# A change to a kernel

A Trainium2 kernel in raw Bass. Each change is traced through the code before it is run; then its result is given, and at the end why.

## The inputs

From the reference program:

~~~python
kernel_name = 'mk_adaln_d2_jaxref_r8_4b4669'
~~~

The reference program's inputs, by name, type and shape:

~~~text
L0_attn_x: float32 [16, 256, 128]
L0_attn_w_q: float32 [128, 1024]
L0_attn_w_kv: float32 [128, 1024]
L0_attn_w_o: float32 [1024, 128]
L0_attn_k_weights: float32 [1, 16, 1, 64]
L0_ffn_norm_weight: float32 [128]
L0_ffn_router_w: float32 [8, 128]
L0_ffn_router_b: float32 [8]
L0_ffn_fc1_w: float32 [8, 512, 128]
L0_ffn_fc1_b: float32 [8, 512]
L0_ffn_fc2_w: float32 [8, 128, 512]
L0_ffn_fc2_b: float32 [8, 128]
L0_c: float32 [16, 128]
L0_wmod: float32 [128, 768]
L1_attn_Wq: float32 [8, 16, 128, 64]
L1_attn_bq: float32 [8, 16, 64]
L1_attn_Wk: float32 [8, 16, 128, 64]
L1_attn_bk: float32 [8, 16, 64]
L1_attn_Wv: float32 [8, 16, 128, 64]
L1_attn_bv: float32 [8, 16, 64]
L1_attn_Wo: float32 [8, 1024, 128]
L1_attn_bo: float32 [8, 128]
L1_attn_ln1_s: float32 [8, 128]
L1_attn_ln1_b: float32 [8, 128]
L1_attn_W1: float32 [8, 128, 512]
L1_attn_b1: float32 [8, 512]
L1_attn_W2: float32 [8, 512, 128]
L1_attn_b2: float32 [8, 128]
L1_attn_ln2_s: float32 [8, 128]
L1_attn_ln2_b: float32 [8, 128]
L1_ffn_Wg: float32 [128, 8]
L1_ffn_We: float32 [8, 128, 128]
L1_ffn_be: float32 [8, 128]
L1_c: float32 [16, 128]
L1_wmod: float32 [128, 768]
~~~

## The kernel

This version passes the check below. Parts that the changes do not touch are left out, as marked.

~~~python
from contextlib import ExitStack
import numpy as np
import concourse.bass as bass
from concourse import mybir
F32 = mybir.dt.float32
F32R = mybir.dt.float32r
BF16 = mybir.dt.bfloat16
I32 = mybir.dt.int32
U32 = mybir.dt.uint32
ALU = mybir.AluOpType
ACT = mybir.ActivationFunctionType
AX = mybir.AxisListType
P = 128
BATCH, SEQ, D = 16, 256, 128
TOKENS = BATCH * SEQ
TILES = TOKENS // P
HEADS, VAL = 16, 64
CH = HEADS * VAL
NC = CH // P
LAYERS = 8
FF = 512
NF = FF // P
EXPERTS = 8
CAP = TOKENS // EXPERTS
MASKED = -1.0e6
MOD_EPS = 1e-5
SA, CA, GA, SB, CB, GB = range(6)
# ... lines 28 to 133 left out
def causal_attention_phase(nc, sem, d, g):
    with ExitStack() as ctx:
        sb = lambda n, s, t=F32: ctx.enter_context(nc.sbuf_tensor(n, s, t))
        ps = lambda n, s: ctx.enter_context(nc.psum_tensor(n, s, F32))
# ... lines 138 to 163 left out
        turn = [ps(f"a_turn{i}", [P, 512]) for i in range(2)]
# ... lines 165 to 192 left out
        def _(act):
# ... lines 194 to 196 left out
            def modulate(b):
                act.wait_ge(c["h_filled"], b + 2)
                act.activation(h[:], misc[:, 0:SEQ], ACT.Identity, bias=g["mod"][:, 0, SA, bass.ds(b, 1)],
                               scale=g["mod"][:, 0, CA, bass.ds(b, 1)]).then_inc(c["h_ready"], 1)
            def drain_q(b, j):
                act.wait_ge(c["q_filled"], 4 * b + j + 2)
                for k in range(2):
                    last = act.activation(q_t[:, 2 * j + k, :], bank[j][:, k * SEQ:(k + 1) * SEQ], ACT.Copy,
                                          scale=g["kw"][:, 2 * j + k:2 * j + k + 1])
# ... lines 206 to 213 left out
            def heads(b, last_turn):
                for p in range(PAIRS + 1):
                    if p < PAIRS:
# ... lines 217 to 220 left out
                        for k in range(2):
                            act.activation(probs[:, s, k, 0:P], pair[s][:, k, 0:P], ACT.Exp,
                                           bias=negmax[:, p, k:k + 1])
# ... lines 224 to 254 left out
        def _(dve):
# ... lines 256 to 266 left out
            def normalise(b):
                dve.wait_ge(c["rstd_ready"], b + 2)
                for i in range(QT):
                    dve.tensor_scalar(xn[:, i, :], g["x"][:, bass.ds(b * QT + i, 1), :], moments[:, i, 0:1], rstd[:, i, :],
                                      ALU.subtract, ALU.mult).then_inc(c["xn_ready"], 1)
# ... lines 272 to 477 left out
def router_phase(nc, sem, d, g):
    with ExitStack() as ctx:
        sb = lambda n, s, t=F32: ctx.enter_context(nc.sbuf_tensor(n, s, t))
        ps = lambda n, s: ctx.enter_context(nc.psum_tensor(n, s, F32))
# ... lines 482 to 500 left out
        w_in, b_in, w_ready, bn_done, stats_ready, var_ready, rstd_ready = (
# ... lines 502 to 530 left out
        def _(act):
            def modulate(n, s):
                act.wait_ge(c["x_turned"], n + 2)
                for k in range(2):
                    cols = slice(k * SEQ, (k + 1) * SEQ)
                    act.activation(h_t[:, s, cols], turned_x[s][:, cols], ACT.Identity, bias=g["mod"][:, 0, SB, bass.ds(2 * n + k, 1)],
                                   scale=g["mod"][:, 0, CB, bass.ds(2 * n + k, 1)]).then_inc(c["h_ready"], 1)
            def turn(n, s, more):
                if more:
                    act.wait_ge(c["logits_filled"], n + 1)
                    modulate(n + 1, 1 - s)
                act.wait_ge(c["h_turned"], n + 2)
                act.wait_ge(c["ms_ready"], n + 1)
                act.wait_ge(c["squared"], GT * n + 1)
                for i in range(GT):
                    act.activation(square[:, i, :], turned_h[s][:, i, :], ACT.Square, scale=float(D) ** -0.5,
                                   accum_out=mean_sq[:, i, :]).then_inc(c["squared"], 1)
# ... lines 548 to 550 left out
        def _(dve):
# ... lines 552 to 554 left out
            def normalise(n, s):
                for i in range(GT):
                    dve.tensor_scalar(xn[:, s, i, :], g["x"][:, bass.ds(n * GT + i, 1), :], moments[:, bass.ds(n * GT + i, 1), 0:1],
                                      rstd[:, bass.ds(n * GT + i, 1)], ALU.subtract, ALU.mult).then_inc(c["xn_ready"], 1)
            def turn(n, s, more):
# ... lines 560 to 576 left out
        def _(pe):
# ... lines 578 to 582 left out
            def turn(n, s, more):
# ... lines 584 to 598 left out
def select_phase(nc, sem, d, g):
    with ExitStack() as ctx:
        sb = lambda n, s, t=F32: ctx.enter_context(nc.sbuf_tensor(n, s, t))
        ps = lambda n, s: ctx.enter_context(nc.psum_tensor(n, s, F32))
        ET = [P, EXPERTS, TILES]
        QB = CAP // P
        VALS = 5
# ... lines 606 to 610 left out
        before = sb("s_before", [P, P], BF16)
# ... lines 612 to 632 left out
        values = sb("s_values", [P, EXPERTS * TILES, QB, VALS], BF16)
# ... lines 634 to 645 left out
        step, prefixed, hot_ready, slotted, split_step = (sem("s_" + n) for n in "step prefixed hot_ready slotted split_step".split())
# ... lines 647 to 802 left out
def experts_phase(nc, sem, d, g):
    with ExitStack() as ctx:
        sb = lambda n, s, t=F32: ctx.enter_context(nc.sbuf_tensor(n, s, t))
        ps = lambda n, s: ctx.enter_context(nc.psum_tensor(n, s, F32))
        QB = CAP // P
        zeros = sb("e_zeros", [P, 8, D])
        bias = sb("e_bias", [LAYERS, 2 * CH])
# ... lines 810 to 814 left out
        w2 = sb("e_w2", [P, EXPERTS, NF, D])
# ... lines 816 to 822 left out
        hid = sb("e_hid", [P, 2, NF, CAP])
# ... lines 824 to 959 left out
def combine_phase(nc, sem, d, g):
    with ExitStack() as ctx:
# ... lines 962 to 981 left out
        def _(act):
            for b in range(BATCH):
                act.activation(diag[:, b, :], g["ident"][:], ACT.Copy, scale=g["mod"][:, 0, GB, b:b + 1]).then_inc(diag_ready, 1)
        @block.vector
        def _(dve):
            for q in range(QX):
                dve.wait_ge(loaded[q], 16)
                dve.wait_ge(gate_filled, q + 1)
                for t in range(8 * q, 8 * q + 8):
                    dve.scalar_tensor_tensor(term[:, t, :], total[:, t, :], g["inv_gates"][:, t:t + 1],
                                             gate[q][:, (t // 2) % 4, :], ALU.mult, ALU.mult).then_inc(term_ready, 1)
# ... lines 993 to 1002 left out
def stack_entry_phase(nc, sem, d, g):
    with ExitStack() as ctx:
        sb = lambda n, s, t=F32: ctx.enter_context(nc.sbuf_tensor(n, s, t))
        ps = lambda n, s: ctx.enter_context(nc.psum_tensor(n, s, F32))
# ... lines 1007 to 1014 left out
        xn_ready, x_turned, state_t_ready = (sem("n_" + n) for n in "xn_ready x_turned state_t_ready".split())
# ... lines 1016 to 1022 left out
        def _(act):
            for n in range(TURNS):
                act.wait_ge(x_turned, n + 1)
                for k in range(2):
                    cols = slice(k * SEQ, (k + 1) * SEQ)
                    last = act.activation(g["state_t"][:, n, cols], turned_x[n % 2][:, cols], ACT.Identity,
                                          bias=g["mod"][:, 1, SA, 2 * n + k:2 * n + k + 1],
                                          scale=g["mod"][:, 1, CA, 2 * n + k:2 * n + k + 1])
                last.then_inc(state_t_ready, 1)
            act.wait_ge(state_t_ready, TURNS)
        @block.vector
        def _(dve):
            tile_moments(dve, g["x"], stats, moments, bn_done, stats_ready)
            for n in range(TURNS):
# ... lines 1037 to 1039 left out
                for i in range(GT):
                    t = n * GT + i
                    dve.tensor_scalar(xn[:, n % 2, i, :], g["x"][:, t, :], moments[:, t, 0:1], rstd[:, t:t + 1],
                                      ALU.subtract, ALU.mult).then_inc(xn_ready, 1)
        @block.tensor
        def _(pe):
            for n in range(TURNS):
                pe.wait_ge(xn_ready, GT * n + GT)
                if n >= 2:
                    pe.wait_ge(state_t_ready, n - 1)
# ... lines 1050 to 1052 left out
def stack_phase(nc, sem, d, g):
    UNIT = 4 * P
    UNITS = LAYERS * (TOKENS // UNIT)
    PER = TOKENS // UNIT
    LN_EPS, Z_EPS, LEAST_SUM = 1e-6, 1e-6, 1e-30
    with ExitStack() as ctx:
        sb = lambda n, s, t=F32: ctx.enter_context(nc.sbuf_tensor(n, s, t))
        ps = lambda n, s: ctx.enter_context(nc.psum_tensor(n, s, F32))
# ... lines 1061 to 1063 left out
        raw_2 = sb("t_raw_2", [P, NF, D])
# ... lines 1065 to 1070 left out
        w2 = sb("t_w2", [P, NF, D])
# ... lines 1072 to 1082 left out
        sum_k = sb("t_sum_k", [P, 2, 2, NC])
        sum_kv = sb("t_sum_kv", [P, 2, 2, NC])
        z_scale = sb("t_z_scale", [P, 2, 2, NC])
# ... lines 1086 to 1092 left out
        y1 = sb("t_y1", [P, UNIT])
        x1 = sb("t_x1", [P, 2, UNIT])
        x1_hi = sb("t_x1_hi", [P, UNIT], F32R)
        x1_lo = sb("t_x1_lo", [P, UNIT], F32R)
        hid = sb("t_hid", [P, NF, UNIT])
        y2 = sb("t_y2", [P, UNIT])
# ... lines 1099 to 1108 left out
        m0 = ps("t_m0", [P, UNIT])
        m1 = ps("t_m1", [P, UNIT])
        names = ("k_filled k_exp k_ready q_filled q_exp q_less_one q_ready v_filled v_drained kv_step scale_ready kv_ready "
                 "ln_ready recip_ready att_ready o_filled y1_ready z1_ready z1_turned bn1_done stats1_ready var1_ready rstd1_ready "
                 "n1_ready n1_turned x1_ready x1_hi_ready x1_split w1_filled hid_ready w2_filled y2_ready z2_ready z2_turned "
                 "bn2_done stats2_ready var2_ready rstd2_ready n2_ready n2_turned state_t_ready x_hi_ready x_split "
                 "w_hi_ready w_ready b3_ready wo_ready w1_hi_ready w1_ready w2_ready "
                 "raw_w_in raw_b_in raw_o_in raw_1_in raw_2_in").split()
        c = {n: sem("t_" + n) for n in names}
        zeroed, const_in, free_seen = sem("t_zeroed"), sem("t_const_in"), sem("t_free_seen")
        block = ctx.enter_context(nc.Block())
        layer_of = lambda u: u >> 3
        place_of = lambda u: u & 7
        KV_STEPS = 4
        def run(eng, step):
            for t in range(4):
# ... lines 1125 to 1131 stand in the diff
            return 0 <= at - lag < UNITS
        def layer_in_range(u):
            layer = layer_of(u)
            if not isinstance(layer, int):
                layer = nc.s_assert_within(layer, 0, LAYERS - 1, skip_runtime_bounds_check_because="units end at 63")
            return layer
        @block.sync
        def _(sp):
            start_counters(sp, c.values())
            sp.sem_inc(c["state_t_ready"], PER)
# ... lines 1142 to 1144 left out
            with sp.Fori(0, LAYERS) as n:
                once, thrice = sp.snap(n + 1), sp.snap(3 * n + 1)
                sp.wait_ge(c["w_ready"], thrice)
                sp.sem_inc(free_seen, 1)
                sp.dma_start(raw_w[:, 0, :], d["wk"][bass.ds(n, 1), :, :].rearrange("a p c -> (a p) c")).then_inc(c["raw_w_in"], 16)
                sp.dma_start(raw_w[:, 1, :], d["wq"][bass.ds(n, 1), :, :].rearrange("a p c -> (a p) c")).then_inc(c["raw_w_in"], 16)
                sp.dma_start(raw_w[:, 2, :], d["wv"][bass.ds(n, 1), :, :].rearrange("a p c -> (a p) c")).then_inc(c["raw_w_in"], 16)
                sp.wait_ge(c["b3_ready"], once)
                sp.sem_inc(free_seen, 1)
                for kind in range(2):
                    for half in range(2):
                        row = 32 * (2 * kind + half)
                        sp.dma_start(raw_b[row:row + 3, :, :],
                                     g["bias_dram"][bass.ds(n, 1), :, kind * CH:(kind + 1) * CH]
# ... lines 1159 to 1161 left out
                sp.dma_start(raw_o[:], d["wo"][bass.ds(n, 1), :, :, :].rearrange("a p k c -> (a p) k c")).then_inc(c["raw_o_in"], 16)
                sp.wait_ge(c["w1_ready"], once)
                sp.sem_inc(free_seen, 1)
                sp.dma_start(raw_1[:], d["w1"][bass.ds(n, 1), :, :].rearrange("a p c -> (a p) c")).then_inc(c["raw_1_in"], 16)
                sp.wait_ge(c["w2_ready"], once)
                sp.sem_inc(free_seen, 1)
                sp.dma_start(raw_2[:], d["w2"][bass.ds(n, 1), :, :, :].rearrange("a p k c -> (a p) k c")).then_inc(c["raw_2_in"], 16)
        @block.tensor
        def _(pe):
            pe.wait_ge(zeroed, 6)
            ident = g["ident"][:]
            def biases(t, q):
                pe.wait_ge(c["k_ready"], 4 * t + q + 1)
                pe.wait_ge(c["q_ready"], 4 * t + q + 1)
                for kind, out in ((0, k_ps), (1, q_ps)):
                    for half in range(2):
                        rows = slice(32 * (2 * kind + half), 32 * (2 * kind + half) + 3)
                        pe.matmul(out[:, half * UNIT:(half + 1) * UNIT], b3[rows, q, :], ones_b[rows, :],
                                  start=True, stop=False, skip_group_check=True)
# ... lines 1181 to 1185 left out
            def keys(t, s, q):
                for half in range(2):
                    last = three_pass(k_ps[:, half * UNIT:(half + 1) * UNIT], 0, 2 * q + half, s, False)
                last.then_inc(c["k_filled"], 1)
            def queries(t, s, q):
                for half in range(2):
                    last = three_pass(q_ps[:, half * UNIT:(half + 1) * UNIT], 1, 2 * q + half, s, False)
                last.then_inc(c["q_filled"], 1)
            def values(t, s, q, half):
                pe.wait_ge(c["v_drained"], 8 * t + 2 * q + half + 1)
                three_pass(v_ps[:], 2, 2 * q + half, s, True).then_inc(c["v_filled"], 1)
            def project(u, s, q):
                pe.wait_ge(c["att_ready"], 4 * u + q + 2)
                if q == 0:
                    pe.wait_ge(c["y1_ready"], u + 1)
                    pe.wait_ge(c["wo_ready"], layer_of(u) + 2)
                for chunk in (2 * q, 2 * q + 1):
# ... lines 1203 to 1299 stand in the diff
            act.wait_ge(const_in, 32)
            def param(u, k):
# ... lines 1302 to 1308 stand in the diff
            def exp_keys(t, q):
                act.wait_ge(c["k_filled"], 4 * t + q + 2)
                act.activation(exp_k[:], k_ps[:], ACT.Exp, bias=-1.0).then_inc(c["k_exp"], 1)
            def exp_queries(t, q):
                act.wait_ge(c["q_filled"], 4 * t + q + 2)
                act.activation(exp_q[:], q_ps[:], ACT.Exp, bias=-1.0).then_inc(c["q_exp"], 1)
            def log_z(u, s, q):
                if q == 0:
                    act.wait_ge(c["scale_ready"], u + 2)
                act.wait_ge(c["att_ready"], 4 * u + q)
                for k in range(2):
                    for n in range(2):
                        chunk, cols = 2 * q + k, slice(n * SEQ, (n + 1) * SEQ)
                        last = act.activation(recip[:, q % 2, k * UNIT + n * SEQ:k * UNIT + (n + 1) * SEQ],
                                              feat_q[:, s, chunk, cols], ACT.Ln, bias=1.0,
                                              scale=z_scale[:, s, n, chunk:chunk + 1])
                last.then_inc(c["ln_ready"], 1)
# ... lines 1326 to 1382 stand in the diff
                    exp_queries(t, 3)
# ... lines 1384 to 1397 stand in the diff
            dve.wait_ge(const_in, 32)
            dve.wait_ge(zeroed, 6)
            def swap_bias(layer):
                dve.wait_ge(c["raw_b_in"], 64 * layer + 65)
                dve.tensor_copy(b3[:], raw_b[:]).then_inc(c["b3_ready"], 1)
            def swap(layer, k):
                dve.wait_ge(c["w_hi_ready"], 3 * layer + k + 2)
                dve.tensor_tensor(w_lo[:, k, :], raw_w[:, k, :], w_hi[:, k, :].bitcast(F32), ALU.subtract).then_inc(c["w_ready"], 1)
            def feature_k(t, s, q):
                dve.wait_ge(c["k_exp"], 4 * t + q + 2)
                if not isinstance(t, int) or 4 * t + q >= 1:
                    dve.wait_ge(c["v_drained"], 8 * t + 2 * q - 1)
                for k in range(2):
                    for n in range(2):
                        cols = slice(k * UNIT + n * SEQ, k * UNIT + (n + 1) * SEQ)
                        last = dve.scalar_tensor_tensor(feat_k[:, q % 2, cols], exp_k[:, cols], 1.0, k_ps[:, cols], ALU.min, ALU.max,
                                                        accum_out=sum_k[:, s, n, 2 * q + k:2 * q + k + 1])
                last.then_inc(c["k_ready"], 1)
            def values(t, s, q, k):
                if k == 0:
                    dve.wait_ge(c["k_ready"], 4 * t + q + 2)
                dve.wait_ge(c["v_filled"], 8 * t + 2 * q + k + 2)
                for n in range(2):
                    last = dve.tensor_tensor_reduce(junk[:, n, :], v_ps[:, n * SEQ:(n + 1) * SEQ],
# ... lines 1422 to 1432 stand in the diff
                dve.tensor_tensor(kv_all[:], sum_kv[:, s, :, :], kv_bias[:], ALU.add).then_inc(c["kv_step"], 1)
                dve.reciprocal(inv_sum[:], least[:]).then_inc(c["kv_step"], 1)
                dve.wait_ge(c["kv_step"], KV_STEPS * u + 5)
                dve.scalar_tensor_tensor(neg_mean[:, s, :, :], kv_all[:], -1.0, inv_sum[:], ALU.mult, ALU.mult).then_inc(c["kv_ready"], 1)
            def feature_q(t, s, q):
                dve.wait_ge(c["q_exp"], 4 * t + q + 2)
                dve.tensor_scalar(exp_q[:], exp_q[:], 1.0, -1.0, ALU.min, ALU.add).then_inc(c["q_less_one"], 1)
                dve.wait_ge(c["q_less_one"], 4 * t + q + 2)
                dve.scalar_tensor_tensor(feat_q[:, s, 2 * q:2 * q + 2, :], exp_q[:].rearrange("p (k t) -> p k t", k=2), 1.0,
                                         q_ps[:].rearrange("p (k t) -> p k t", k=2), ALU.add, ALU.max).then_inc(c["q_ready"], 1)
            def attention(u, s, q):
                if q == 0:
                    dve.wait_ge(c["kv_ready"], u + 2)
                dve.wait_ge(c["recip_ready"], 4 * u + q + 2)
                for k in range(2):
                    for n in range(2):
                        chunk, cols = 2 * q + k, slice(n * SEQ, (n + 1) * SEQ)
                        last = dve.tensor_scalar(feat_q[:, s, chunk, cols], recip[:, q % 2, k * UNIT + n * SEQ:k * UNIT + (n + 1) * SEQ],
                                                 -1.0, neg_mean[:, s, n, chunk:chunk + 1], ALU.add, ALU.mult)
                last.then_inc(c["att_ready"], 1)
            def layernorm_stats(u, j, bank, turned, bn_done, stats_ready):
                dve.wait_ge(turned, u + 2)
                for i in range(4):
                    dve.bn_stats(stats[:, j, i, :], bank[:, i * P:(i + 1) * P]).then_inc(bn_done, 1)
                dve.wait_ge(bn_done, 4 * u + 5)
                dve.memset(carrier[:, j:j + 1], 0.0)
                for i in range(4):
                    dve.bn_aggr(moments[:, j, i, :], stats[:, j, i, :]).then_inc(stats_ready, 1)
            def normalise(u, j, bank, out, rstd_ready, ready):
                dve.wait_ge(rstd_ready, u + 2)
# ... lines 1463 to 1535 stand in the diff
            pool.memset(ones_b[:], 1.0).then_inc(zeroed, 1)
            pool.memset(b3[:], 0.0).then_inc(zeroed, 1)
            pool.memset(raw_b[:], 0.0).then_inc(zeroed, 1)
            pool.memset(ln_eps[:], LN_EPS).then_inc(zeroed, 1)
            pool.memset(carrier[:], 0.0).then_inc(zeroed, 1)
            pool.memset(pool_carrier[:], 0.0).then_inc(zeroed, 1)
# ... lines 1542 to 1544 left out
            def copy(out, in_):
                return pool.tensor_scalar(out, in_, 1.0, 0.0, ALU.mult, ALU.add)
            def swap_wo(layer):
                pool.wait_ge(c["raw_o_in"], 16 * layer + 17)
                carry(0)
                copy(wo[:], raw_o[:]).then_inc(c["wo_ready"], 1)
            def swap_w1(layer):
                pool.wait_ge(c["raw_1_in"], 16 * layer + 17)
                carry(1)
                copy(w1_hi[:], raw_1[:]).then_inc(c["w1_hi_ready"], 1)
                pool.wait_ge(c["w1_hi_ready"], layer + 2)
                pool.tensor_tensor(w1_lo[:], raw_1[:], w1_hi[:].bitcast(F32), ALU.subtract).then_inc(c["w1_ready"], 1)
            def swap_w2(layer):
                pool.wait_ge(c["raw_2_in"], 16 * layer + 17)
                carry(2)
                copy(w2[:], raw_2[:]).then_inc(c["w2_ready"], 1)
            def rstd_of(u, j, stats_ready, var_ready, rstd_ready):
                pool.wait_ge(stats_ready, 4 * u + 5)
                pool.tensor_tensor(var_eps[:, j, :, :], moments[:, j, :, 1:2], ln_eps[:].unsqueeze(2), ALU.add).then_inc(var_ready, 1)
                pool.wait_ge(var_ready, u + 2)
                pool.tensor_tensor(rstd[:, j, :, :], var_eps[:, j, :, :], g["neghalf"][:, 0:4].unsqueeze(2), ALU.pow).then_inc(rstd_ready, 1)
            def split_x(t, s):
# ... lines 1567 to 1585 stand in the diff
            for t in range(4):
                step(t, t)
            with pool.Fori(0, LAYERS - 1) as layer:
# ... lines 1589 to 1603 stand in the diff
def stack_exit_phase(nc, sem, d, g):
    with ExitStack() as ctx:
        GT = 4
        TURNS = TILES // GT
        gated = ctx.enter_context(nc.sbuf_tensor("x_gated", [P, 2, GT * P], F32))
        turned = [ctx.enter_context(nc.psum_tensor(f"x_turned{i}", [P, GT, D], F32)) for i in range(2)]
# ... lines 1610 to 1612 left out
        def _(act):
            for n in range(TURNS):
                if n >= 2:
                    act.wait_ge(turned_back, n - 1)
                for k in range(2):
                    last = act.activation(gated[:, n % 2, k * SEQ:(k + 1) * SEQ], g["state_t"][:, n, k * SEQ:(k + 1) * SEQ],
                                          ACT.Copy, scale=g["mod"][:, 1, GA, 2 * n + k:2 * n + k + 1])
# ... lines 1620 to 1636 left out
def top2_phase(nc, sem, d, g):
    with ExitStack() as ctx:
        sb = lambda n, s, t=F32: ctx.enter_context(nc.sbuf_tensor(n, s, t))
        ps = lambda n, s: ctx.enter_context(nc.psum_tensor(n, s, F32))
# ... lines 1641 to 1674 left out
        bias = sb("m_bias", [P, 2, GT, D])
# ... lines 1676 to 1690 left out
        def _(sp):
            start_counters(sp, c.values())
# ... lines 1693 to 1700 left out
        def _(pool):
# ... lines 1702 to 1706 left out
            with pool.Fori(0, TURNS // 2) as m:
                for s in range(2):
                    n = 2 * m + s
                    x = g["x"][:, bass.ds(n * GT, GT), :]
                    for k in range(2):
# ... lines 1712 to 1716 left out
                        pool.tensor_tensor(part, part, bias[:, s, 2 * k:2 * k + 2, :], ALU.add).then_inc(c["added"], 1)
                        pool.wait_ge(c["added"], 2 * (2 * n + k) + 3)
                        pool.tensor_tensor(part, part,
                                           gate_row[:, bass.ds(2 * n + k, 1), :].broadcast_to([P, 2, D]), ALU.mult).then_inc(c["gated"], 1)
# ... lines 1721 to 1724 left out
        def _(act):
            act.wait_ge(w_in, 32)
            act.activation(w_hi[:], w_raw[:], ACT.Copy).then_inc(w_hi_ready, 1)
            for b in range(BATCH):
                act.activation(diag[:, b, :], g["ident"][:], ACT.Copy, scale=g["mod"][:, 1, GB, b:b + 1]).then_inc(diag_ready, 1)
# ... lines 1730 to 1732 left out
            def modulate(n, s):
                act.wait_ge(c["h_filled"], n + 2)
                for k in range(2):
                    cols = slice(k * SEQ, (k + 1) * SEQ)
                    act.activation(h[:, cols], h_ps[:, cols], ACT.Identity, bias=g["mod"][:, 1, SB, bass.ds(2 * n + k, 1)],
                                   scale=g["mod"][:, 1, CB, bass.ds(2 * n + k, 1)]).then_inc(c["h_ready"], 1)
                act.wait_ge(c["h_ready"], 2 * n + 3)
                act.activation(h_hi[:, s, :], h[:], ACT.Copy).then_inc(c["h_hi_ready"], 1)
            def turn(n, s, more):
                act.wait_ge(c["shifted"], n + 2)
                act.activation(exps[:], rest[:], ACT.Exp).then_inc(c["exp_ready"], 1)
                if more:
                    modulate(n + 1, 1 - s)
                act.wait_ge(c["weights_turned"], n + 2)
                act.activation(weights_t[:], wt_ps[:], ACT.Copy).then_inc(c["weights_t_ready"], 1)
                act.wait_ge(c["bias_filled"], n + 2)
                act.wait_ge(c["x_added"], n + 1)
                act.activation(bias[:, s, :, :], bias_ps[:], ACT.Copy).then_inc(c["bias_ready"], 1)
            modulate(0, 0)
            paired_turns(act, TURNS, turn)
        @block.vector
        def _(dve):
            tile_moments(dve, g["x"], stats, moments, bn_done, stats_ready)
            dve.wait_ge(w_hi_ready, 1)
            dve.tensor_tensor(w_lo[:], w_raw[:], w_hi[:].bitcast(F32), ALU.subtract).then_inc(w_split, 1)
            def normalise(n):
                for i in range(GT):
                    dve.tensor_scalar(xn[:, i, :], g["x"][:, bass.ds(n * GT + i, 1), :], moments[:, bass.ds(n * GT + i, 1), 0:1],
                                      rstd[:, bass.ds(n * GT + i, 1)], ALU.subtract, ALU.mult).then_inc(c["xn_ready"], 1)
# ... lines 1762 to 1819 left out
            def turn(n, s, more):
                gates(n)
                if more:
                    normalise(n + 1)
                mix(n, s, 0)
                mix(n, s, 1)
                if more:
                    split_h(n + 1, 1 - s)
                mix(n, s, 2)
                mix(n, s, 3)
# ... lines 1830 to 1836 left out
        def _(pe):
# ... lines 1838 to 1857 left out
            def turn(n, s, more):
# ... lines 1859 to 1981 left out
~~~

## The check

Each version is built for the chip and then run in the instruction-level simulator with its race detector on. The run must end, and the outputs must be finite and agree with the reference within bounds. A version can fail by a data race, a semaphore race, a deadlock, NaN or inf, wrong values, a read of memory that it has not written, or a refusal by the build. The simulator fills memory that was never written with NaN and refuses most reads of bytes that still belong to an earlier tile. The race detector takes semaphore waits and drains, with what follows from them, as order. Queue order serves between TensorE's matmuls and transposes, except in the row-tile case below; on another engine it does not order a compute instruction's write after an earlier compute instruction's read, whatever the distance. It also counts as data races, when nothing orders them, two engines on one PSUM bank and 32-partition quadrant, reads included; two matmuls from different row tiles of one tiling mode into one bank and quadrant; and two Pool instructions in which different Q7 cores both read or both write the same 16 partitions, the cores being counted from each operand's start partition. A wait on an engine's compute instruction covers its earlier compute instructions. Most reads of SBUF or PSUM bytes last written under another tensor's name are refused, padding included.

## Change 1, to the kernel above

~~~diff
--- before.py
+++ after.py
@@ -1125,7 +1125,7 @@
                 step(t, t)
             with eng.Fori(0, LAYERS - 1) as layer:
                 for i in range(4, 12):
-                    step(layer * PER + i, 4 + i, closing=layer + 1 if i == 7 else None)
+                    step(layer * PER + i, 4 + i, closing=layer + 1 if i == 7 else None, opening=layer + 1 if i == 8 else None)
             for t in range(UNITS - 4, UNITS + 4):
                 step(t, t)
         def active(at, lag):
@@ -1203,97 +1203,99 @@
                     last = pe.matmul(o_ps[:], wo[:, chunk, :], feat_q[:, s, chunk, :], start=(chunk == 0), stop=(chunk == NC - 1),
                                      skip_group_check=True)
                 last.then_inc(c["o_filled"], 1)
-            def first_feed_forward(t, j):
+            def first_feed_forward(u, j):
                 bank, cols = (m1, m0)[j % 2], slice(j * P, (j + 1) * P)
                 if j == 0:
-                    pe.wait_ge(c["x1_split"], t - 3 + 2)
-                    pe.wait_ge(c["w1_ready"], layer_of(t - 3) + 2)
+                    pe.wait_ge(c["x1_split"], u + 2)
+                    pe.wait_ge(c["w1_ready"], layer_of(u) + 2)
                 else:
-                    pe.wait_ge(c["hid_ready"], 4 * (t - 3) + max(j, 1))
+                    pe.wait_ge(c["hid_ready"], 4 * u + max(j, 1))
                 pe.matmul(bank[:], w1_hi[:, cols], x1_hi[:], start=True, stop=False)
                 pe.matmul(bank[:], w1_hi[:, cols], x1_lo[:], start=False, stop=False)
                 pe.matmul(bank[:], w1_lo[:, cols], x1_hi[:], start=False, stop=True).then_inc(c["w1_filled"], 1)
+            def second_feed_forward(u, follows):
+                pe.wait_ge(c["hid_ready"], 4 * u + 5)
+                pe.wait_ge(c["w2_ready"], layer_of(u) + 2)
+                if follows:
+                    pe.wait_ge(c["state_t_ready"], u - 1 + 2 + PER)
+                for j in range(NF):
+                    last = pe.matmul(m0[:], w2[:, j, :], hid[:, j, :], start=(j == 0), stop=(j == NF - 1))
+                last.then_inc(c["w2_filled"], 1)
             def turn(bank, y, turned):
                 for i in range(4):
                     last = pe.transpose(bank[:, i * P:(i + 1) * P], y[:, i * P:(i + 1) * P], ident)
                 last.then_inc(turned, 1)
-            def step(t, at, closing=None):
-                s = at % 2
+            def step(t, at, closing=None, opening=None):
+                s, r = at % 2, 1 - at % 2
                 A, B, C, Dn, E = (active(at, k) for k in range(5))
+                if C:
+                    project(t - 2, s, 1)
+                if Dn:
+                    pe.wait_ge(c["n1_ready"], 4 * (t - 3) + 5)
+                    turn(m1, y1, c["n1_turned"])
                 if A:
-                    pe.wait_ge(c["x_split"], t + 2)
-                    pe.wait_ge(c["w_ready"], 3 * layer_of(t) + 2)
                     pe.wait_ge(c["b3_ready"], layer_of(t) + 2)
                     biases(t, 0)
-                    keys(t, s, 0)
+                    pe.wait_ge(c["x_split"], t + 2)
                     pe.wait_ge(c["w_ready"], 3 * layer_of(t) + 3)
                     queries(t, s, 0)
-                if E:
-                    pe.wait_ge(c["hid_ready"], 4 * (t - 4) + 5)
-                    pe.wait_ge(c["w2_ready"], layer_of(t - 4) + 2)
-                    if active(at, 5):
-                        pe.wait_ge(c["state_t_ready"], t - 5 + 2 + PER)
-                    for j in range(NF):
-                        last = pe.matmul(m0[:], w2[:, j, :], hid[:, j, :], start=(j == 0), stop=(j == NF - 1))
-                    last.then_inc(c["w2_filled"], 1)
+                    keys(t, s, 0)
+                if B:
+                    values(t - 1, r, 3, 0)
+                if Dn:
+                    first_feed_forward(t - 3, 0)
+                if C:
+                    project(t - 2, s, 2)
+                    project(t - 2, s, 3)
+                if B:
+                    values(t - 1, r, 3, 1)
+                if Dn:
+                    if E:
+                        pe.wait_ge(c["y2_ready"], t - 4 + 2)
+                    first_feed_forward(t - 3, 1)
                 if A:
+                    biases(t, 1)
                     pe.wait_ge(c["w_ready"], 3 * layer_of(t) + 4)
                     values(t, s, 0, 0)
-                if C:
-                    project(t - 2, s, 3)
+                    keys(t, s, 1)
+                    queries(t, s, 1)
                 if Dn:
-                    first_feed_forward(t, 0)
+                    first_feed_forward(t - 3, 2)
                 if A:
                     values(t, s, 0, 1)
                 if Dn:
-                    if E:
-                        pe.wait_ge(c["y2_ready"], t - 4 + 2)
-                    first_feed_forward(t, 1)
-                    first_feed_forward(t, 2)
-                    first_feed_forward(t, 3)
+                    first_feed_forward(t - 3, 3)
+                if B:
+                    project(t - 1, r, 0)
+                if E:
+                    pe.wait_ge(c["z2_ready"], t - 4 + 2)
+                    if Dn:
+                        pe.wait_ge(c["hid_ready"], 4 * (t - 3) + 5)
+                    turn(m0, y2, c["z2_turned"])
+                if A:
+                    values(t, s, 1, 0)
+                    biases(t, 2)
+                    queries(t, s, 2)
                 if C:
                     pe.wait_ge(c["z1_ready"], t - 2 + 2)
                     if Dn:
                         pe.wait_ge(c["hid_ready"], 4 * (t - 3) + 4)
                     turn(m1, y1, c["z1_turned"])
                 if A:
-                    biases(t, 1)
-                    keys(t, s, 1)
-                if E:
-                    pe.wait_ge(c["z2_ready"], t - 4 + 2)
-                    if Dn:
-                        pe.wait_ge(c["hid_ready"], 4 * (t - 3) + 5)
-                    turn(m0, y2, c["z2_turned"])
-                if A:
-                    queries(t, s, 1)
-                    values(t, s, 1, 0)
-                    values(t, s, 1, 1)
-                if B:
-                    project(t - 1, 1 - s, 0)
-                if A:
-                    biases(t, 2)
                     keys(t, s, 2)
-                    queries(t, s, 2)
-                    values(t, s, 2, 0)
-                if C:
-                    pe.wait_ge(c["n1_ready"], 4 * (t - 2) + 5)
-                    turn(m1, y1, c["n1_turned"])
-                if B:
-                    project(t - 1, 1 - s, 1)
-                if A:
-                    values(t, s, 2, 1)
-                    biases(t, 3)
-                    keys(t, s, 3)
                 if E:
                     pe.wait_ge(c["n2_ready"], 4 * (t - 4) + 5)
                     turn(m0, y2, c["n2_turned"])
                 if A:
+                    values(t, s, 1, 1)
+                if Dn:
+                    second_feed_forward(t - 3, E)
+                if A:
+                    values(t, s, 2, 0)
+                    biases(t, 3)
+                    keys(t, s, 3)
                     queries(t, s, 3)
-                    values(t, s, 3, 0)
-                if B:
-                    project(t - 1, 1 - s, 2)
-                if A:
-                    values(t, s, 3, 1)
+                    values(t, s, 2, 1)
             run(pe, step)
         @block.scalar
         def _(act):
@@ -1302,7 +1304,12 @@
                 return params[:, bass.ds(layer_in_range(u), 1), k]
             def split_x(t, s):
                 act.wait_ge(c["state_t_ready"], t + 2)
+                if not isinstance(t, int) or t >= 2:
+                    act.wait_ge(c["v_filled"], 8 * (t - 2) + 9)
                 act.activation(x_hi[:, s, :].unsqueeze(1), g["state_t"][:, bass.ds(place_of(t), 1), :], ACT.Copy).then_inc(c["x_hi_ready"], 1)
+            def first_gelu(u, j):
+                act.wait_ge(c["w1_filled"], 4 * u + j + 2)
+                act.activation(hid[:, j, :], (m1, m0)[j % 2][:], ACT.Gelu_apprx_tanh, bias=param(u, 1 + j)).then_inc(c["hid_ready"], 1)
             def swap(layer, k):
                 act.wait_ge(c["raw_w_in"], 48 * layer + 49)
                 act.activation(w_hi[:, k, :], raw_w[:, k, :], ACT.Copy).then_inc(c["w_hi_ready"], 1)
@@ -1326,57 +1333,68 @@
             def exp_z(u, q):
                 act.wait_ge(c["ln_ready"], 4 * u + q + 2)
                 act.activation(recip[:, q % 2, :], recip[:, q % 2, :], ACT.Exp, scale=-1.0).then_inc(c["recip_ready"], 1)
-            def step(t, at, closing=None):
-                s = at % 2
+            def step(t, at, closing=None, opening=None):
+                s, r = at % 2, 1 - at % 2
                 A, B, C, Dn, E = (active(at, k) for k in range(5))
                 if at == 0:
                     act.preload_act_table_set("natural_log_exp_and_others")
                     for k in range(3):
                         swap(0, k)
                     split_x(0, 0)
+                if Dn:
+                    act.wait_ge(c["n1_turned"], t - 3 + 2)
+                    act.activation(x1[:, r, :], m1[:], ACT.Identity, bias=param(t - 3, 7), scale=param(t - 3, 6)).then_inc(c["x1_ready"], 1)
                 if C:
-                    log_z(t - 2, s, 3)
+                    exp_z(t - 2, 2)
+                if A:
+                    exp_queries(t, 0)
+                if C:
+                    exp_z(t - 2, 3)
+                if B:
+                    log_z(t - 1, r, 0)
                 if A:
                     exp_keys(t, 0)
-                if C:
-                    exp_z(t - 2, 3)
-                if A:
-                    exp_queries(t, 0)
                 if E:
                     act.wait_ge(c["w2_filled"], t - 4 + 2)
                     act.activation(y2[:], m0[:], ACT.Gelu_apprx_tanh, bias=param(t - 4, 5)).then_inc(c["y2_ready"], 1)
+                if Dn:
+                    first_gelu(t - 3, 0)
                 if C:
                     act.wait_ge(c["o_filled"], 4 * (t - 2) + 5)
                     act.activation(y1[:], o_ps[:], ACT.Gelu_apprx_tanh, bias=param(t - 2, 0)).then_inc(c["y1_ready"], 1)
+                if opening is not None:
+                    act.wait_ge(c["v_filled"], 8 * (t - 1) + 9)
+                    swap(opening, 2)
                 if Dn:
-                    for j in range(NF):
-                        act.wait_ge(c["w1_filled"], 4 * (t - 3) + j + 2)
-                        act.activation(hid[:, j, :], (m1, m0)[j % 2][:], ACT.Gelu_apprx_tanh, bias=param(t - 3, 1 + j)).then_inc(c["hid_ready"], 1)
+                    first_gelu(t - 3, 1)
                 if A or B:
                     act.preload_act_table_set("natural_log_exp_and_others")
                 if B:
-                    log_z(t - 1, 1 - s, 0)
+                    exp_z(t - 1, 0)
                 if A:
                     exp_keys(t, 1)
+                    exp_queries(t, 1)
+                if Dn:
+                    first_gelu(t - 3, 2)
+                    first_gelu(t - 3, 3)
+                if A or B:
+                    act.preload_act_table_set("natural_log_exp_and_others")
                 if B:
-                    exp_z(t - 1, 0)
+                    log_z(t - 1, r, 1)
+                    exp_z(t - 1, 1)
                 if A:
-                    exp_queries(t, 1)
-                    if at != UNITS - 1:
-                        split_x(t + 1, 1 - s)
-                if B:
-                    log_z(t - 1, 1 - s, 1)
+                    exp_queries(t, 2)
+                if E:
+                    act.wait_ge(c["n2_turned"], t - 4 + 2)
+                    act.activation(g["state_t"][:, bass.ds(place_of(t - 4), 1), :], m0[:].unsqueeze(1), ACT.Identity,
+                                   bias=param(t - 4, 9), scale=param(t - 4, 8)).then_inc(c["state_t_ready"], 1)
                 if A:
                     exp_keys(t, 2)
-                    exp_queries(t, 2)
                 if B:
-                    exp_z(t - 1, 1)
-                if C:
-                    act.wait_ge(c["n1_turned"], t - 2 + 2)
-                    act.activation(x1[:, s, :], m1[:], ACT.Identity, bias=param(t - 2, 7), scale=param(t - 2, 6)).then_inc(c["x1_ready"], 1)
-                if B:
-                    log_z(t - 1, 1 - s, 2)
+                    log_z(t - 1, r, 2)
                 if A:
+                    if at != UNITS - 1:
+                        split_x(t + 1, r)
                     exp_keys(t, 3)
                     if closing is not None:
                         swap(closing, 0)
@@ -1384,14 +1402,7 @@
                     if closing is not None:
                         swap(closing, 1)
                 if B:
-                    exp_z(t - 1, 2)
-                if E:
-                    act.wait_ge(c["n2_turned"], t - 4 + 2)
-                    act.activation(g["state_t"][:, bass.ds(place_of(t - 4), 1), :], m0[:].unsqueeze(1), ACT.Identity,
-                                   bias=param(t - 4, 9), scale=param(t - 4, 8)).then_inc(c["state_t_ready"], 1)
-                if closing is not None:
-                    act.wait_ge(c["v_filled"], 8 * t + 9)
-                    swap(closing, 2)
+                    log_z(t - 1, r, 3)
             run(act, step)
         @block.vector
         def _(dve):
@@ -1422,11 +1433,12 @@
                                                     feat_k[:, q % 2, k * UNIT + n * SEQ:k * UNIT + (n + 1) * SEQ], 1.0, 0.0,
                                                     ALU.mult, ALU.add, sum_kv[:, s, n, 2 * q + k:2 * q + k + 1])
                 last.then_inc(c["v_drained"], 1)
+            def scale_sums(u, s):
+                dve.wait_ge(c["k_ready"], 4 * u + 5)
+                dve.tensor_scalar(z_scale[:, s, :, :], sum_k[:, s, :, :], 1.0 / Z_EPS, None, ALU.mult).then_inc(c["scale_ready"], 1)
             def finish_sums(u, s):
-                dve.wait_ge(c["k_ready"], 4 * u + 5)
                 dve.wait_ge(c["v_drained"], 8 * u + 9)
                 layer_bv = bv_all[:, bass.ds(layer_in_range(u), 1), :].broadcast_to([P, 2, NC])
-                dve.tensor_scalar(z_scale[:, s, :, :], sum_k[:, s, :, :], 1.0 / Z_EPS, None, ALU.mult).then_inc(c["scale_ready"], 1)
                 dve.tensor_tensor(kv_bias[:], sum_k[:, s, :, :], layer_bv, ALU.mult).then_inc(c["kv_step"], 1)
                 dve.tensor_scalar(least[:], sum_k[:, s, :, :], LEAST_SUM, None, ALU.max).then_inc(c["kv_step"], 1)
                 dve.wait_ge(c["kv_step"], KV_STEPS * u + 3)
@@ -1463,73 +1475,74 @@
                 for i in range(4):
                     dve.tensor_scalar(out[:, i * P:(i + 1) * P], bank[:, i * P:(i + 1) * P], moments[:, j, i, 0:1], rstd[:, j, i, :],
                                       ALU.subtract, ALU.mult).then_inc(ready, 1)
-            def step(t, at, closing=None):
-                s = at % 2
+            def step(t, at, closing=None, opening=None):
+                s, r = at % 2, 1 - at % 2
                 A, B, C, Dn, E = (active(at, k) for k in range(5))
                 if at == 0:
                     swap_bias(0)
                     for k in range(3):
                         swap(0, k)
+                if C:
+                    attention(t - 2, s, 1)
                 if B:
-                    finish_sums(t - 1, 1 - s)
-                if A:
-                    feature_k(t, s, 0)
+                    values(t - 1, r, 2, 0)
+                if Dn:
+                    normalise(t - 3, 0, m1, y1, c["rstd1_ready"], c["n1_ready"])
+                if B:
+                    feature_k(t - 1, r, 3)
+                    if opening is not None:
+                        swap_bias(opening)
+                        swap(opening, 0)
+                    feature_q(t - 1, r, 3)
+                    if opening is not None:
+                        swap(opening, 1)
+                    scale_sums(t - 1, r)
+                    values(t - 1, r, 2, 1)
+                if Dn:
+                    dve.wait_ge(c["x1_ready"], t - 3 + 2)
+                    dve.tensor_copy(x1_hi[:], x1[:, r, :]).then_inc(c["x1_hi_ready"], 1)
                 if C:
+                    attention(t - 2, s, 2)
                     attention(t - 2, s, 3)
                 if A:
                     feature_q(t, s, 0)
-                    values(t, s, 0, 0)
+                if B:
+                    values(t - 1, r, 3, 0)
+                if A:
+                    feature_k(t, s, 0)
+                if B:
+                    values(t - 1, r, 3, 1)
                 if E:
                     dve.wait_ge(c["y2_ready"], t - 4 + 2)
                     dve.tensor_tensor(y2[:], y2[:], x1[:, s, :], ALU.add).then_inc(c["z2_ready"], 1)
+                if B:
+                    finish_sums(t - 1, r)
+                if opening is not None:
+                    swap(opening, 2)
+                if A:
+                    values(t, s, 0, 0)
+                if B:
+                    attention(t - 1, r, 0)
+                if A:
+                    feature_k(t, s, 1)
+                    values(t, s, 0, 1)
+                    feature_q(t, s, 1)
+                if E:
+                    layernorm_stats(t - 4, 1, m0, c["z2_turned"], c["bn2_done"], c["stats2_ready"])
                 if C:
                     dve.wait_ge(c["y1_ready"], t - 2 + 2)
                     dve.tensor_tensor(y1[:].unsqueeze(1), y1[:].unsqueeze(1), g["state_t"][:, bass.ds(place_of(t - 2), 1), :],
                                       ALU.add).then_inc(c["z1_ready"], 1)
                 if A:
-                    values(t, s, 0, 1)
+                    values(t, s, 1, 0)
+                if E:
+                    normalise(t - 4, 1, m0, y2, c["rstd2_ready"], c["n2_ready"])
                 if C:
                     layernorm_stats(t - 2, 0, m1, c["z1_turned"], c["bn1_done"], c["stats1_ready"])
                 if A:
-                    feature_k(t, s, 1)
-                if E:
-                    layernorm_stats(t - 4, 1, m0, c["z2_turned"], c["bn2_done"], c["stats2_ready"])
-                if A:
-                    values(t, s, 1, 0)
-                    feature_q(t, s, 1)
+                    feature_q(t, s, 2)
                     values(t, s, 1, 1)
-                if B:
-                    attention(t - 1, 1 - s, 0)
-                if C:
-                    normalise(t - 2, 0, m1, y1, c["rstd1_ready"], c["n1_ready"])
-                if A:
                     feature_k(t, s, 2)
-                    values(t, s, 2, 0)
-                    feature_q(t, s, 2)
-                if B:
-                    attention(t - 1, 1 - s, 1)
-                if A:
-                    values(t, s, 2, 1)
-                if E:
-                    normalise(t - 4, 1, m0, y2, c["rstd2_ready"], c["n2_ready"])
-                if C:
-                    dve.wait_ge(c["x1_ready"], t - 2 + 2)
-                    dve.tensor_copy(x1_hi[:], x1[:, s, :]).then_inc(c["x1_hi_ready"], 1)
-                if A:
-                    feature_k(t, s, 3)
-                    if closing is not None:
-                        swap_bias(closing)
-                        swap(closing, 0)
-                    values(t, s, 3, 0)
-                    feature_q(t, s, 3)
-                    if closing is not None:
-                        swap(closing, 1)
-                if B:
-                    attention(t - 1, 1 - s, 2)
-                if A:
-                    values(t, s, 3, 1)
-                    if closing is not None:
-                        swap(closing, 2)
             run(dve, step)
         @block.gpsimd
         def _(pool):
@@ -1567,19 +1580,23 @@
                 pool.wait_ge(c["x_hi_ready"], t + 2)
                 pool.tensor_tensor(x_lo[:, s, :].unsqueeze(1), g["state_t"][:, bass.ds(place_of(t), 1), :],
                                    x_hi[:, s, :].bitcast(F32).unsqueeze(1), ALU.subtract).then_inc(c["x_split"], 1)
-            def step(t, at):
-                s = at % 2
+            def step(t, at, closing=None):
+                s, r = at % 2, 1 - at % 2
+                C, Dn, E = (active(at, k) for k in (2, 3, 4))
                 if at == 0:
                     split_x(0, 0)
-                if active(at, 2):
+                if Dn:
+                    pool.wait_ge(c["x1_hi_ready"], t - 3 + 2)
+                    pool.tensor_tensor(x1_lo[:], x1[:, r, :], x1_hi[:].bitcast(F32), ALU.subtract).then_inc(c["x1_split"], 1)
+                if closing is not None:
+                    pool.wait_ge(c["o_filled"], 4 * (t - 2) + 5)
+                    swap_wo(closing)
+                if E:
+                    rstd_of(t - 4, 1, c["stats2_ready"], c["var2_ready"], c["rstd2_ready"])
+                if C:
                     rstd_of(t - 2, 0, c["stats1_ready"], c["var1_ready"], c["rstd1_ready"])
-                if active(at, 4):
-                    rstd_of(t - 4, 1, c["stats2_ready"], c["var2_ready"], c["rstd2_ready"])
                 if active(at, 0) and at != UNITS - 1:
-                    split_x(t + 1, 1 - s)
-                if active(at, 2):
-                    pool.wait_ge(c["x1_hi_ready"], t - 2 + 2)
-                    pool.tensor_tensor(x1_lo[:], x1[:, s, :], x1_hi[:].bitcast(F32), ALU.subtract).then_inc(c["x1_split"], 1)
+                    split_x(t + 1, r)
             swap_wo(0)
             swap_w1(0)
             swap_w2(0)
@@ -1589,15 +1606,11 @@
                 t0 = layer * PER
                 for i in range(4, 12):
                     t = t0 + i
-                    if i == 9:
-                        pool.wait_ge(c["o_filled"], 4 * (t - 2) + 5)
-                        swap_wo(layer + 1)
-                    if i == 11:
-                        pool.wait_ge(c["w1_filled"], 4 * (t - 4) + 5)
+                    step(t, 4 + i, closing=layer + 1 if i == 9 else None)
+                    if i == 10:
+                        pool.wait_ge(c["w1_filled"], 4 * (t - 3) + 5)
                         swap_w1(layer + 1)
-                    step(t, 4 + i)
-                    if i == 11:
-                        pool.wait_ge(c["w2_filled"], t - 4 + 2)
+                        pool.wait_ge(c["w2_filled"], t - 3 + 2)
                         swap_w2(layer + 1)
             for t in range(UNITS - 4, UNITS + 4):
                 step(t, t)
~~~

### Trace

1. The diff, in order.
- `run`: the loop step gains `opening=layer + 1 if i == 8`.
- PE: `first_feed_forward` takes u; `second_feed_forward` becomes a function; the order changes. The transpose of n1 and `project` 1 to 3 go to step t for units t-3 and t-2. `values(t - 1, r, 3, *)` runs one step late, `second_feed_forward(t - 3)` one step early. Banks m0, m1, v_ps, k_ps, q_ps, o_ps.
- ACT: `split_x` gains a `v_filled` wait; gelus split up; x1 written for t-3 in slot r; `swap(opening, 2)` replaces the closing swap of V.
- DVE: `scale_sums` is cut out of `finish_sums`; key and query group 3 and values 2 and 3 move to the next step; b3 and w swaps go under `opening`.
- Pool: x1_lo moves first, for t-3; `swap_wo` goes inside step at i == 9, w1 and w2 to i == 10.

2. Ranges. The loop runs t = 8*layer + i, i = 4..11, layers 0..6, so t = 4..59, with `at` = 8..15 and equal parity; prologue 0..3, tail 60..67. Group 3 of unit 63 is done at t=64 under B; the second feed forward of unit 63 at t=66 under Dn; its transposes at t=67 under E. Slot r = 1 - at%2 is the parity of t-1 and t-3. No unit is lost.

3. Are the weights replaced too early? At i=7, t=8*layer+7, ACT swaps w_hi 0 after `exp_keys(t, 3)` and w_hi 1 after `exp_queries(t, 3)`; the k_filled and q_filled waits cover the readers. V of unit t is still to come in step t+1. There (i=8) ACT does `act.wait_ge(c["v_filled"], 8 * (t - 1) + 9)`, which is 1 + 8 fills for every unit through t-1, then swaps slot 2. DVE does `swap_bias(opening)` after `feature_k(t - 1, r, 3)`, whose k_exp chain covers both biases of group 3, and w_lo 1 after feature_q. PE's first use of the new query and key weights waits for w_ready 3*layer_of(t)+3, then +4 for values. Closed.

4. Pool swaps. At i=9, t-2 = 8*layer+7, and o_filled 4(t-2)+5 covers the last `project` of the layer; `project(t - 1, r, 0)` later in that PE step needs the new wo. At i=10, t-3 = 8*layer+7; w1_filled 4(t-3)+5 and w2_filled t-3+2 are both met in PE step t, which needs nothing from Pool after `split_x`. Closed.

5. x_hi, x_lo: can `split_x(t + 1, r)` overwrite slot r while `values(t - 1, r, 3, 1)` reads it? The added wait, with argument t+1, asks v_filled 8(t-1)+9, all eight fills of unit t-1. PE queue order puts its keys and queries before the last of them. Pool's x_lo follows x_hi_ready. Units 0 and 1 are first uses of their slots.

6. Bank m1 in step t: DVE `normalise(t - 3)` reads z1; PE waits n1_ready 4(t-3)+5 and transposes; ACT reads it into x1; ff 0 waits x1_split, after that read; ff 2 waits hid_ready 4u+2, gelu 0; turn z1 waits hid_ready 4(t-3)+4, gelus 0 to 2. The bank then rests until the next step's normalise and n1 turn.

Bank m0: ACT y2 reads it; ff 1 waits y2_ready; ff 3 waits hid_ready 4u+3; turn z2 waits 4u+5; the n2 turn waits n2_ready; `second_feed_forward` waits state_t_ready t-4+10, which is 9 initial plus t-3 increments, so ACT has read m0. No collision.

7. hid: gelu(t-2, 0) in step t+1 writes hid while second_feed_forward(t-3) may read it? ACT's `act.wait_ge(c["w2_filled"], t - 4 + 2)` in step t+1 is for unit t-3 and sits before `first_gelu`. x1_hi: DVE's x1_ready wait follows ACT's gelu 3 of the previous unit, hence that unit's w1 fills; Pool's read precedes x1_split, which PE awaited. x1[r] held unit t-5; DVE's z2 read precedes n1_ready of t-3, which reaches ACT through n1_turned. Y1: ACT writes after o_filled, behind the n1 transposes in PE order.

8. Does ACT's `log_z(t - 1, r, 0)` see all of feat_q? It waits scale_ready u+2. `scale_sums` stands after `feature_q(t - 1, r, 3)`, and a wait covers the engine's earlier instructions. recip slot 0 needs att_ready 4(t-1), which is attention(t-2, 2); slot 1 needs attention(t-2, 3), by 4(t-1)+1. Both hold.

9. DVE same-engine hazards. The Trainium skill's Vector page says the DRAIN does not make a same-engine read after write safe, and by the check queue order on DVE does not order a write after an earlier read either, so each needs a wait or an explicit drain. `finish_sums` lost its k_ready wait, but `scale_sums` made the same wait earlier on DVE. kv_step still counts four. feat_k: `feature_k(t, s, 0)` waits v_drained 8t-1, values(t-1, 2, 1), the last user of slot 0; group 1 waits 8t+1, all of t-1. feat_q chunks of slot s were read by project(t-2, q); PE issues these before queries(t, q), whose fill reaches DVE through q_exp. sum_k's old readers were awaited through kv_step and scale_ready. neg_mean[r] last served attention(t-3, 3), which ACT's log_z(t-2, 1) awaited before recip_ready let DVE into attention(t-2, 1). z_scale's last reader, log_z(t-3, 3), precedes k_exp(t-1, 3). Moments of slot 0 were read by normalise(t-3), and x1_ready comes back through n1_turned.

10. Deadlock, middle step. DVE attention(t-2, 1) needs exp_z of step t-1. values(t-1, 2, 0) is filled in PE step t-1; that frees PE's values(t-1, 2, 1). feature_k/q 3 need exps at the end of ACT step t-1; ACT's final log_z(t-2, 3) needs only attention(t-2, 1). PE turns n1, then biases 0 needs k_ready and q_ready 4t+1: supplied. ACT: x1, exp_z 2, exp_queries 0, exp_z 3, log_z 0; DVE's x1_hi and attention 2 and 3 need only these. Pool x1_lo lets ff 0 go, behind values(t-1, 3, 0); values(t-1, 3, 1) follows; y2, gelu 0, y1, gelu 1 are fed.

11. Second half. exp_z(t-1, 0) lets attention(t-1, 0) go, then project 0. Gelus 2 and 3 follow ff 2 and 3; turn z2 has z2_ready. Pool serves stats2 before stats1, and DVE produces them in that order. biases 2 needs feature_k/q(t, 1), already past; turn z1 has z1_ready; normalise(t-4) feeds the n2 turn and ACT's state_t. values(t, 1, 1) precedes feature_k(t, 2), and PE reaches it after keys 2 without that feature. biases 3 needs feature_k/q(t, 2). PE's last values(t, 2, 1) waits for DVE values(t, 2, 0), the second item of the next DVE step, whose needs are met. No cycle.

12. First trips. t=0: values(0, 2, 1) waits on DVE step 1, where B holds; log_z(0, 2) waits att_ready 2, attention(0, 0). At t=3, E is false, so the state wait is skipped and hid_ready 5 guards m0. Tail t=64: A is false, B runs group 3; the table preload is under `A or B`.

13. Forecast: no fault is found. The riskiest new access is V of the old layer read a step late, closed by `act.wait_ge(c["v_filled"], 8 * (t - 1) + 9)` and its twin in `split_x`. What remains is a hazard in left-out lines. The version should pass.

Verdict before the run: it passes the check (chance of passing: 85 in 100).

### Result

The version passed the check. It also gave the right result on a Trainium2 chip.

## Why change 1 passed

A near version deadlocked:

~~~text
DeadlockException: Deadlock detected!
simulate(): machine quiescent with 26 timeline(s) still parked — deadlock:
  core 0 I-10886: parked on SemWait { wait: SyncWait { sync_type: semaphore, id: 215, ant_name: Some("t_z2_turned"), wait_mode: sem_ge_reg, wait_value: None, wait_reg: Some("DVE_tmp_10299") }, receive_overhead_ns: 7 }
  core 0 I-12194: parked on SemWait { wait: SyncWait { sync_type: semaphore, id: 213, ant_name: Some("t_stats2_ready"), wait_mode: sem_ge_reg, wait_value: None, wait_reg: Some("Pool_tmp_12163") }, receive_overhead_ns: 35 }
[cut]
~~~

From that version to this one:

~~~diff
--- before.py
+++ after.py
@@ -1581,5 +1581,5 @@
                 pool.tensor_tensor(x_lo[:, s, :].unsqueeze(1), g["state_t"][:, bass.ds(place_of(t), 1), :],
                                    x_hi[:, s, :].bitcast(F32).unsqueeze(1), ALU.subtract).then_inc(c["x_split"], 1)
-            def step(t, at, closing=None, opening=None):
+            def step(t, at, closing=None):
                 s, r = at % 2, 1 - at % 2
                 C, Dn, E = (active(at, k) for k in (2, 3, 4))
@@ -1589,4 +1589,7 @@
                     pool.wait_ge(c["x1_hi_ready"], t - 3 + 2)
                     pool.tensor_tensor(x1_lo[:], x1[:, r, :], x1_hi[:].bitcast(F32), ALU.subtract).then_inc(c["x1_split"], 1)
+                if closing is not None:
+                    pool.wait_ge(c["o_filled"], 4 * (t - 2) + 5)
+                    swap_wo(closing)
                 if E:
                     rstd_of(t - 4, 1, c["stats2_ready"], c["var2_ready"], c["rstd2_ready"])
@@ -1604,8 +1607,5 @@
                 for i in range(4, 12):
                     t = t0 + i
-                    step(t, 4 + i)
-                    if i == 9:
-                        pool.wait_ge(c["o_filled"], 4 * (t - 2) + 5)
-                        swap_wo(layer + 1)
+                    step(t, 4 + i, closing=layer + 1 if i == 9 else None)
                     if i == 10:
                         pool.wait_ge(c["w1_filled"], 4 * (t - 3) + 5)
~~~

The tightest place is Pool's refill of `wo` at `i == 9`. There `t - 1` is 8*layer+8, the first unit of the next layer. PE's `project(t - 1, r, 0)` waits `pe.wait_ge(c["wo_ready"], layer_of(u) + 2)`, that is layer+3, which only `swap_wo(layer + 1)` supplies. Later on the same PE queue stands `turn(m0, y2, c["z2_turned"])`.

In the near version `swap_wo` followed the whole Pool step, so Pool first entered `rstd_of(t - 4, 1, ...)` and waited for `stats2_ready`. DVE could not produce it without `z2_turned`, and PE could not turn z2 before the new `wo`. The message shows two of these links: DVE parked on `t_z2_turned`, Pool on `t_stats2_ready`. The PE link on `wo_ready` is not in the printed part; it follows from the code, and the diff bears it out, since apart from an unused parameter it moves only `swap_wo` with its wait.

Here `swap_wo(closing)` stands inside `step`, ahead of both `rstd_of` calls. Its own wait, `o_filled` 4*(t-2)+5, is met by `project(t - 2, s, 3)`, earlier in that PE step. It also stands after the `x1_lo` write, which `first_feed_forward(t - 3, 0)` needs before that project. The rule comes from the code: waits on in-order queues must not form a cycle.

The trace in hindsight. Step 4 decided it by noting that `project(t - 1, r, 0)` "later in that PE step needs the new wo", but it did not set `swap_wo` against Pool's `stats2_ready` wait. Step 11 passed project 0 without `wo_ready`, so the real risk was only half closed.

Step 6 is false in "The bank then rests until the next step's normalise": after the z1 turn, `layernorm_stats(t - 2, 0, m1, ...)` reads m1 in the same step, ordered by `z1_turned`. Step 1 is false in "project 1 to 3 go to step t": `project(t - 2, s, 3)` was there already; only 1 and 2 moved.

Steps 5 and 6 rest on starting counts set in left-out lines. The result bears these out and settles the deadlock question for this order.

To carry over. When a software pipeline is reordered, place each once-per-layer weight refill on its queue before any wait whose producer sits behind the first use of the new weights, and after any work that the refill's own wait depends on.
